# A change to a kernel

A Trainium2 kernel in raw Bass. Each change is traced through the code before it is run; then its result is given, and at the end why.

## The inputs

From the reference program:

~~~python
kernel_name = 'mk_xattn_ffn_d2_seqx_r8_e1b8ba'
~~~

The reference program's inputs, by name, type and shape:

~~~text
x: float32 [8, 128, 128]
ctx_1024: float32 [8, 120, 128]
L0_xattn_Wq: float32 [128, 128]
L0_xattn_bq: float32 [128]
L0_xattn_Wk: float32 [128, 128]
L0_xattn_bk: float32 [128]
L0_xattn_Wv: float32 [128, 128]
L0_xattn_bv: float32 [128]
L0_xattn_Wo: float32 [128, 128]
L0_xattn_bo: float32 [128]
L0_ffn_w_gate: float32 [512, 128]
L0_ffn_w_up: float32 [512, 128]
L0_ffn_w_down: float32 [128, 512]
L1_xattn_Wq: float32 [128, 128]
L1_xattn_bq: float32 [128]
L1_xattn_Wk: float32 [128, 128]
L1_xattn_bk: float32 [128]
L1_xattn_Wv: float32 [128, 128]
L1_xattn_bv: float32 [128]
L1_xattn_Wo: float32 [128, 128]
L1_xattn_bo: float32 [128]
L1_ffn_W1: float32 [512, 128]
L1_ffn_b1: float32 [512]
L1_ffn_W2: float32 [128, 512]
L1_ffn_b2: float32 [128]
L1_ffn_scale: float32 []
~~~

## The kernel

This version passes the check below. Parts that the changes do not touch are left out, as marked.

~~~python
from contextlib import ExitStack
import numpy as np
import concourse.bass as bass
from concourse import mybir
ALU = mybir.AluOpType
ACT = mybir.ActivationFunctionType
AX = mybir.AxisListType
F32 = mybir.dt.float32
F16 = mybir.dt.float16
BF16 = mybir.dt.bfloat16
B, S, D = 8, 128, 128
KK = 120
H, HD = 16, 8
L = 2
R = 32
G = H * R // 128
PER = H // G
LG = L * G
VW = HD + 1
VP = 2 * VW
INNER = 512
NC = INNER // 128
SCALE = 1.0 / float(np.sqrt(HD))
EPS = 1e-5
BIAS16 = 0x4200
ROUND = 1.5 * 2.0 ** 23 + BIAS16
# ... lines 27 to 32 stand in the diff
KVO = 4
KP = 3 * R + PER
KF = 2
# ... lines 36 to 38 left out
NP = 8
# ... lines 40 to 49 stand in the diff
        def ps(name, shape, dt=F32):
            return ctx.enter_context(nc.psum_tensor(name, shape, dt))
        def sem(name):
# ... lines 53 to 81 stand in the diff
        vx = sb("vx", [KK, B, L * H, VP])
# ... lines 83 to 87 left out
        xnt = sb("xnt", [128, 2, 128])
        qf = sb("qf", [128, 2, D])
        qx = sb("qx", [128, QR, G, 4, PER * HD], F16)
        qs = sb("qs", [128, QS, G, 128], F16)
        mxn = sb("mxn", [128, 2, 128], F16)
# ... lines 93 to 129 left out
        psA = ps("psA", [128, 2, 512])
        psB = ps("psB", [128, 2, 512])
        psO = ps("psO", [128, 512])
        psTw = ps("psT", [128, 512])
        psT = psTw[:, 0:256].bitcast(F16)
# ... lines 135 to 147 stand in the diff
        d_k1 = [sem(f"d_k1_{c}") for c in range(B // K1S)]
        d_sh = [sem("d_sh0"), sem("d_sh1")]
        s_init, s_kzero0, s_kzero, s_bqs, s_ozero = (sem(n) for n in (
            "s_init", "s_kzero0", "s_kzero", "s_bqs", "s_ozero"))
        s_mzero = sem("s_mzero")
# ... lines 153 to 155 left out
        s_tx, s_xnt, s_q, s_qf, s_qhi, s_qx = (sem(n) for n in (
            "s_tx", "s_xnt", "s_q", "s_qf", "s_qhi", "s_qx"))
        s_qta, s_qsa, s_a, s_max, s_tm, s_sh = (sem(n) for n in (
            "s_qta", "s_qsa", "s_a", "s_max", "s_tm", "s_sh"))
# ... lines 160 to 171 left out
        s_xh, s_xl, s_od, s_eb, s_w1e, s_w2e, s_hp, s_ht, s_y1 = (sem(n) for n in (
            "s_xh", "s_xl", "s_od", "s_eb", "s_w1e", "s_w2e", "s_hp", "s_ht", "s_y1"))
        s_fzero = sem("s_fzero")
        MAIN = range(1, 11)
        SECOND = range(11, 17)
        LAST = range(17, L * B + 13)
        def at(step, j, *args, n=L * B):
            if 0 <= j < n:
                step(j, *args)
# ... lines 181 to 199 stand in the diff
                sp.dma_start(hsel[:, :], half_sel).then_inc(d_b1, 16)
            def send_even(b):
                sp.wait_ge(s_xl, b + 1)
# ... lines 203 to 212 left out
            def send_kf(b, i0, i1):
                sp.wait_ge(s_kzero0, 1)
                sp.wait_ge(s_kfl, G * (b + 1))
                sp.wait_ge(s_kfh, G * (b + 1))
                for i in range(i0, i1):
                    sp.dma_start(kbd[i:3 * R:PER, i, :, b, :], kf[i:3 * R:PER, b, :, :]).then_inc(d_kf[b], 16)
# ... lines 219 to 228 left out
            def send_k1(c, part):
# ... lines 230 to 236 left out
                for i in range(PER):
                    sp.dma_start(kbd[part * R + i:part * R + R:PER, i, :, b0:b1, :],
                                 (kl if part == 1 else kh)[R * i:R * (i + 1), 1, b0 * KK:b1 * KK]).then_inc(d_k1[c], 16)
            def send_shift(j):
                sp.wait_ge(s_sh, j + 1)
# ... lines 242 to 253 stand in the diff
            send_k0(1, 0, 0, 4)
            send_shift(2)
# ... lines 256 to 301 left out
        def _(pool):
# ... lines 303 to 306 left out
            def zero_vx():
                pool.memset(vx[:, :, :, VP - 1:VP].rearrange("p b h r -> p (b h) r"), 1.0).then_inc(s_vz, 1)
                pool.memset(vx[:, :, :, 0:VW].rearrange("p b h r -> p (b h) r"), 0.0).then_inc(s_vz, 1)
                pool.memset(ones[:, :], 1.0).then_inc(s_vz, 1)
            def zero_kbd(c):
                b0, b1 = K0[c]
# ... lines 313 to 328 stand in the diff
                pool.tensor_copy(qx[:, j % QR, :, 0:2, :],
                                 q.unsqueeze(2).to_broadcast([128, G, 2, PER * HD])).then_inc(s_qhi, 1)
            def rstd(k):
                pool.wait_ge(s_ve, k + 1)
                if k == 0:
                    pool.wait_ge(s_init, 1)
                if RS <= k < L * B + RS:
                    pool.wait_ge(s_qf, k - RS + 1)
                elif k >= L * B + RS:
                    pool.wait_ge(s_xn, k - L * B - RS + 1)
                pool.tensor_tensor(rs[:, k % RS:k % RS + 1], ve[:, k % 2:k % 2 + 1], mhalf[:, :],
                                   ALU.pow).then_inc(s_rs, 1)
# ... lines 341 to 362 left out
            def add_bias(k):
# ... lines 364 to 369 left out
                col = (BI_O, BI_O + D, BI_2)[k // B]
# ... lines 371 to 378 stand in the diff
                add_bias(2 * B + b)
# ... lines 380 to 387 left out
            def part_odd(b):
# ... lines 389 to 392 left out
                if b >= 2:
# ... lines 394 to 411 stand in the diff
            rstd(4)
            add_bias(0)
            hi_q(3)
# ... lines 415 to 494 left out
            for t in LAST:
                at(hi_xn, t - 16, n=B)
                at(add_bias1, t - 15, n=B)
                at(rstd1, t - 15, n=B)
# ... lines 499 to 518 stand in the diff
                act.wait_ge(s_wr, 1)
                act.wait_ge(s_init, 4)
                for w in range(3):
# ... lines 522 to 548 stand in the diff
                act.wait_ge(s_kfl, G * (b + 1))
                act.wait_ge(s_kfh, G * (b + 1))
                for i in range(i0, i1):
                    act.dma_start(kbd[i:3 * R:PER, i, :, b, :], kf[i:3 * R:PER, b, :, :]).then_inc(d_kf[b], 16)
            def send_k0(c, part, i0, i1):
# ... lines 554 to 558 left out
                    act.wait_ge(s_kh, c + 1)
# ... lines 560 to 568 stand in the diff
                    act.wait_ge(s_vz, 3)
                act.copy(vx[:, b, :, VW:VW + HD], psO[0:KK, 0:256].rearrange("p (h d) -> p h d", d=HD)).then_inc(s_vx, 1)
            def copy_qsa(j):
                act.wait_ge(s_qta, j + 1)
                if j >= QS:
                    act.wait_ge(s_b, G * (j - QS + 1))
                act.copy(qs[:, j % QS, :, :], psT[:, :].rearrange("p (g s) -> p g s", g=G)).then_inc(s_qsa, 1)
            def exp(j, g):
                u = G * j + g
                act.wait_ge(s_b, u + 1)
                if u >= PR:
                    act.wait_ge(s_pv, u - PR + 1)
                act.activation(pt[:, u % PR, :], psB[0:KK, u % 2, :], ACT.Exp).then_inc(s_exp, 1)
# ... lines 582 to 633 left out
            def send_odd(b):
                act.wait_ge(s_xl, b + 1)
                act.wait_ge(s_xh, 2 * (b + 1))
# ... lines 637 to 675 stand in the diff
            copy_ot(0)
            copy_qsa(3)
            exp(1, 2)
            exp(1, 3)
            for t in MAIN:
# ... lines 681 to 687 stand in the diff
# ... lines 688 to 694 left out
                at(exp, t + 1, 3)
            for t in SECOND:
# ... lines 697 to 703 stand in the diff
                at(copy_ot, t)
                at(exp, t + 1, 1)
                at(exp, t + 1, 2)
# ... lines 707 to 712 left out
        def _(dve):
# ... lines 714 to 720 stand in the diff
                if k < B:
                    dve.wait_ge(d_x0 if b < 2 else d_x1, 16)
                else:
                    dve.wait_ge(s_x2 if k < 2 * B else s_x3, b + 1)
                dve.bn_stats(st[:, k % 2, :], x[:, b, :]).then_inc(s_st, 1)
                dve.wait_ge(s_st, k + 1)
                if k >= 2 * B + 2:
                    dve.wait_ge(s_xn, k - 2 * B - 1)
                dve.bn_aggr(mv[:, k % 2, :], st[:, k % 2, :]).then_inc(s_mv, 1)
                dve.wait_ge(s_mv, k + 1)
                if k >= 2:
                    dve.wait_ge(s_rs, k - 1)
                dve.tensor_scalar(ve[:, k % 2:k % 2 + 1], mv[:, k % 2, 1:2], EPS, None, ALU.add).then_inc(s_ve, 1)
# ... lines 734 to 746 left out
            def lo_k(ly, c):
# ... lines 748 to 750 left out
                dve.scalar_tensor_tensor(out=kl[:, ly, b0 * KK:b1 * KK], in0=psK[:, 0:(b1 - b0) * KK],
                                         scalar=kb[:, ly:ly + 1], in1=kh[:, ly, b0 * KK:b1 * KK],
                                         op0=ALU.add, op1=ALU.subtract).then_inc(s_kl, 1)
            def lo_k1(c):
# ... lines 755 to 768 stand in the diff
                dve.wait_ge(d_bias, 16)
                dve.tensor_tensor(bias[:, BI_O:BI_O + L * D], psO[:, 0:L * D], bias[:, BI_O:BI_O + L * D],
# ... lines 771 to 782 stand in the diff
            def row_max(j, g):
                u = G * j + g
                dve.wait_ge(s_a, u + 1)
                if j >= 2 and g == 0:
                    dve.wait_ge(s_tm, j - 1)
                dve.tensor_reduce(mxn[:, j % 2, g:H:G],
                                  psA[:, u % 2, 0:PER * KK].rearrange("p (i k) -> p i k", i=PER),
# ... lines 790 to 797 stand in the diff
# ... lines 798 to 910 left out
            def outer_weights(b):
# ... lines 912 to 914 left out
                dve.scalar_tensor_tensor(out=w2e[:, b % 2, :, :],
# ... lines 916 to 918 left out
                                         op0=ALU.mult, op1=ALU.add).then_inc(s_w2e, 1)
            def stats1(b):
                stats(2 * B + b)
# ... lines 922 to 928 stand in the diff
                                  rs[:, (L * B + b) % RS:(L * B + b) % RS + 1], ALU.subtract, ALU.mult).then_inc(s_xn, 1)
            def norm_ffn(b):
# ... lines 931 to 933 left out
                dve.tensor_scalar(xr[:, b % 2, :], x[:, b, :], fmv[:, b % 2, 0:1], frs[:, b % 2:b % 2 + 1],
# ... lines 935 to 977 stand in the diff
# ... lines 978 to 1020 left out
        def _(pe):
            read = {"psA0": None, "psA1": None, "psO": (s_ozero, 1), "psT": None, "psK": None, "psX": None}
            def take(bank, reader, count):
                if read[bank]:
                    pe.wait_ge(*read[bank])
                read[bank] = (reader, count)
            def project_k(ly, c):
# ... lines 1028 to 1035 left out
                pe.matmul(psK[:, 0:(b1 - b0) * KK], watt[:, ly * D:(ly + 1) * D], ctxt[:, b0 * KK:b1 * KK],
                          start=True, stop=True).then_inc(s_k, 1)
            def project_k1(c):
# ... lines 1039 to 1091 stand in the diff
                take("psO", s_bo, 1)
                for ly in range(L):
                    mm = pe.matmul(psO[:, ly * D:(ly + 1) * D], bvb[:, ly, :],
# ... lines 1095 to 1101 stand in the diff
                for g in range(G):
                    mm = pe.transpose(psT[:, g * 128:(g + 1) * 128],
                                      qx[:, j % QR, g, :, :].rearrange("p c n -> p (c n)"),
                                      i16[:, :])
                mm.then_inc(s_qta, 1)
# ... lines 1107 to 1122 stand in the diff
                                pe.wait_ge(d_k0[c], 16 * 3 * PER)
# ... lines 1124 to 1134 stand in the diff
                              maska[:, :].unsqueeze(1).to_broadcast([128, PER, KK]), start=True, stop=False)
                pe.matmul(psA[:, u % 2, 0:PER * KK], qs[0:KP, j % QS, g, :], kbd[:, :, g, b, :],
                          start=ly == 1, stop=True).then_inc(s_a, 1)
            def pass_b(j, g):
# ... lines 1139 to 1151 stand in the diff
                              skip_group_check=True)
                for i in range(PER):
                    mm = pe.matmul(psB[0:KK, u % 2, i * 128:(i + 1) * 128],
                                   kbd[:, i, g, b, :], qs[0:KP, j % QS, g, :],
                                   start=ly == 1, stop=True, skip_group_check=ly == 0)
                mm.then_inc(s_b, 1)
# ... lines 1158 to 1218 left out
            def pair_weights(b):
# ... lines 1220 to 1223 left out
                take(banks[1][0], s_w2e, b + 1)
                pe.matmul(banks[0][1], od[:, b % 2, 0, :], ev[:, b % 2, :], start=True, stop=True)
# ... lines 1226 to 1232 stand in the diff
                else:
                    pe.wait_ge(s_ht, NC * (b - 1))
                for c in range(NC):
                    mm = pe.matmul(psB[:, b % 2, c * 128:(c + 1) * 128], w1e[:, b % 2, c * 128:(c + 1) * 128],
                                   xnt[:, k % 2, :], start=True, stop=True)
                mm.then_inc(s_hp, 1)
            def outer(b):
                pe.wait_ge(s_w2e, b + 1)
                take("psX", s_x4, b + 1)
                for c in range(NC):
                    pe.wait_ge(s_ht, NC * b + c + 1)
                    mm = pe.matmul(psX[:, :], ht[:, b % 2, c, :], w2e[:, b % 2, c, :],
                                   start=c == 0, stop=c == NC - 1)
# ... lines 1246 to 1294 stand in the diff
            values(0, 3)
            pass_a(2, 1)
            for t in MAIN:
# ... lines 1298 to 1315 left out
                at(values, t, 1)
# ... lines 1317 to 1323 stand in the diff
                at(turn_qa, t + 2)
# ... lines 1325 to 1340 left out
                at(values, t, 2)
# ... lines 1342 to 1348 stand in the diff
                at(outer, t - 17, n=B)
                at(turn_xn1, t - 14, n=B)
def kernel(**inputs):
# ... lines 1352 to 1361 left out
    mask = _np.where(keys > rows, -1e30, 0.0).astype(_ml.bfloat16)[ORDER]
    eye = _np.eye(128, dtype=_np.float32)
    paired = _np.arange(D).reshape(G // 2, 2, PER, HD).transpose(0, 2, 1, 3).reshape(D)
# ... lines 1365 to 1388 stand in the diff
    arrays, args = {}, []
# ... lines 1390 to 1392 left out
        args.append(nc.dram_tensor(name, v.shape, _mybir.dt.from_np(v.dtype), kind="ExternalInput").ap())
# ... lines 1394 to 1397 left out
~~~

## The check

Each version is built for the chip and then run in the instruction-level simulator with its race detector on. The run must end, and the outputs must be finite and agree with the reference within bounds. A version can fail by a data race, a semaphore race, a deadlock, NaN or inf, wrong values, a read of memory that it has not written, or a refusal by the build. The simulator fills memory that was never written with NaN and refuses most reads of bytes that still belong to an earlier tile.

## Change 1, to the kernel above

~~~diff
--- before.py
+++ after.py
@@ -27,6 +27,7 @@
 TINY = 1e-5
 QMAX = 127.0
 QR = 2
+QV = 1
 QS = 4
 RS = 4
 PR = 6
@@ -40,10 +41,14 @@
 PAIRS = [(a, half) for a in range(NC) for half in range(2)]
 ORDER = [1 + 2 * a + 2 * NC * half for a, half in PAIRS] + [2 + 2 * a + 2 * NC * half for a, half in PAIRS]
 ORDER += [t for t in range(S) if t not in ORDER]
-W_KV, W_Q, W_O = 0, 512, 768
-BI_Q, BI_O, BI_2, BI_S = 0, 256, 512, 640
-BI_N = 641
-def build(nc, x_in, ctx_t, w_kf, w_att, w_ffn0, w_ffn1, bias_row, b1_col, id32, mask_a, mask_b, bias_k, bias_v, k_one, half_sel, out):
+W_Q, W_O = 512, 640
+BI_Q, BI_O, BI_2, BI_S = 0, 128, 384, 512
+BI_N = 513
+KI_B, KI_C = D, D + 6
+QI_W, QI_B, QI_X = D, 2 * D, 3 * D
+CI_A, CI_M, CI_V, CI_S = 0, KK // 2, KK // 2 + 64, KK // 2 + 66
+CI_N = CI_S + PER
+def build(nc, x_in, k_in, q_in, c_in, w_att, w_ffn0, w_ffn1, bias_row, b1_col, k_one, half_sel, out):
     with ExitStack() as ctx:
         def sb(name, shape, dt=F32):
             return ctx.enter_context(nc.sbuf_tensor(name, shape, dt))
@@ -53,29 +58,29 @@
             return ctx.enter_context(nc.semaphore(name))
         x = sb("x", [128, B, D])
         xb = sb("xb", [128, B, D])
-        ctxt = sb("ctxt", [128, B * KK])
-        watt = sb("watt", [128, 1024])
+        ki = sb("ki", [128, KI_C + B * KK])
+        wkf, kb, ctxt = ki[:, 0:D].rearrange("p (g n) -> p g n", g=G), ki[:, KI_B:KI_C], ki[:, KI_C:KI_C + B * KK]
+        qi = sb("qi", [128, QI_X + B * S])
+        i32, wq0, bq0, xt = qi[:, 0:D], qi[:, QI_W:QI_B], qi[:, QI_B:QI_X], qi[:, QI_X:QI_X + B * S]
+        ci = sb("ci", [128, CI_N])
+        maska, maskb = ci[:, CI_A:CI_M].bitcast(BF16), ci[0:KK, CI_M:CI_V].bitcast(BF16)
+        bvc, sel = ci[:, CI_V:CI_S], ci[0:KP, CI_S:CI_N]
+        watt = sb("watt", [128, 896])
         wf0 = sb("wf0", [128, 3, INNER])
         wf1 = sb("wf1", [128, 2, INNER])
         bias = sb("bias", [128, BI_N])
         b1c = sb("b1c", [128, NC])
-        i32 = sb("i32", [128, 128])
         i16 = sb("i16", [128, 128], F16)
         ibf = sb("ibf", [128, 128], BF16)
-        maska = sb("maska", [128, KK], BF16)
-        maskb = sb("maskb", [KK, 128], BF16)
         ones = sb("ones", [128, 128])
         mhalf = sb("mhalf", [128, 1])
         magic = sb("magic", [128, 1])
         nmagic = sb("nmagic", [128, 1])
         bqs = sb("bqs", [128, L * D])
         cen = sb("cen", [128, 128])
-        wkf = sb("wkf", [128, G, 3 * R])
         wqc = sb("wqc", [128, L * D])
-        bvc = sb("bvc", [128, L])
         bvb = sb("bvb", [128, L, D])
-        kb = sb("kb", [128, L + G])
-        kf = sb("kf", [3 * R, KF, G, KK], F16)
+        kf = sb("kf", [KP, KF, G, KK], F16)
         kh = sb("kh", [128, L, B * KK], F16)
         kl = sb("kl", [128, L, B * KK], F16)
         kbd = sb("kbd", [KP, PER, G, B, KK], F16)
@@ -135,13 +140,14 @@
         psK = ps("psK", [128, 512])
         psX = ps("psX", [128, 128])
         warm = sb("warm", [128, INNER], BF16)
-        d_x0, d_x1, d_ctx0, d_ctx1, d_wkf, d_wkv, d_wq, d_wo, d_bq, d_bias, d_i32, d_maska, d_maskb, d_kb, d_bvc = (
-            sem(n) for n in ("d_x0", "d_x1", "d_ctx0", "d_ctx1", "d_wkf", "d_wkv", "d_wq", "d_wo", "d_bq", "d_bias",
-                             "d_i32", "d_maska", "d_maskb", "d_kb", "d_bvc"))
+        scr = sb("scr", [128, 1])
+        d_x0, d_x1, d_xt0, d_xt1, d_ki, d_ctx1, d_qi, d_ci, d_wkv, d_wo, d_bias = (sem(n) for n in (
+            "d_x0", "d_x1", "d_xt0", "d_xt1", "d_ki", "d_ctx1", "d_qi", "d_ci", "d_wkv", "d_wo", "d_bias"))
+        s_qv, s_qvh, s_kxd, s_kxa, s_kxp, s_kone = (sem(n) for n in ("s_qv", "s_qvh", "s_kxd", "s_kxa", "s_kxp", "s_kone"))
         s_warm, s_vz, s_cen, s_cq, s_wqc, s_id, s_bvb, s_vb, s_bo = (sem(n) for n in (
             "s_warm", "s_vz", "s_cen", "s_cq", "s_wqc", "s_id", "s_bvb", "s_vb", "s_bo"))
         d_wf0, d_wf1, d_b1, d_out = sem("d_wf0"), sem("d_wf1"), sem("d_b1"), sem("d_out")
-        d_kone0, d_kone1 = sem("d_kone0"), sem("d_kone1")
+        d_kone = sem("d_kone")
         d_kf = [sem(f"d_kf{b}") for b in range(KF)]
         s_kf, s_kfh, s_kfl = (sem(n) for n in ("s_kf", "s_kfh", "s_kfl"))
         d_k0 = [sem(f"d_k0_{c}") for c in range(len(K0))]
@@ -181,19 +187,16 @@
         block = ctx.enter_context(nc.Block())
         @block.sync
         def _(sp):
-            xv = x_in.rearrange("b s d -> s b d")
-            def ones_of(b0, b1):
-                return k_one[:, :, b0 * KK:b1 * KK]
-            sp.dma_start(ctxt[:, 0:KF * KK], ctx_t[:, 0:KF * KK]).then_inc(d_ctx0, 16)
-            sp.dma_start(x[:, 0:2, :], xv[:, 0:2, :]).then_inc(d_x0, 16)
-            sp.dma_start(watt[:, W_Q:W_O], w_att[:, W_Q:W_O]).then_inc(d_wq, 16)
-            sp.dma_start(maska[:, :], mask_a).then_inc(d_maska, 16)
-            sp.dma_start(kbd[3 * R:KP, :, :, 0:KF, :].rearrange("p i g b k -> p (i g) (b k)"), ones_of(0, KF)).then_inc(d_kone0, 16)
-            sp.dma_start(ctxt[:, KF * KK:B * KK], ctx_t[:, KF * KK:B * KK]).then_inc(d_ctx1, 16)
+            sp.dma_start(ki[:, 0:KI_C + KK], k_in[:, 0:KI_C + KK]).then_inc(d_ki, 16)
+            sp.dma_start(x[:, 0:2, :].rearrange("p b d -> p (b d)"), x_in[:, 0:2 * D]).then_inc(d_x0, 16)
+            sp.dma_start(ci[:, :], c_in).then_inc(d_ci, 16)
+            sp.dma_start(ki[:, KI_C + KK:KI_C + B * KK], k_in[:, KI_C + KK:KI_C + B * KK]).then_inc(d_ctx1, 16)
             def load_x():
-                sp.dma_start(x[:, 2:B, :], xv[:, 2:B, :]).then_inc(d_x1, 16)
+                sp.dma_start(x[:, 2:B, :].rearrange("p b d -> p (b d)"), x_in[:, 2 * D:B * D]).then_inc(d_x1, 16)
+            def load_ones():
+                sp.dma_start(kbd[3 * R:KP, :, :, 1:B, :].rearrange("p i g b k -> p (i g) (b k)"), k_one).then_inc(d_kone, 16)
             def load_wo():
-                sp.dma_start(watt[:, W_O:1024], w_att[:, W_O:1024]).then_inc(d_wo, 16)
+                sp.dma_start(watt[:, W_Q:896], w_att[:, W_Q:896]).then_inc(d_wo, 16)
             def load_ffn1():
                 sp.dma_start(wf1[:, :, :], w_ffn1.rearrange("p (a n) -> p a n", a=2)).then_inc(d_wf1, 16)
                 sp.dma_start(b1c[:, :], b1_col).then_inc(d_b1, 16)
@@ -242,12 +245,11 @@
                 if j >= QS:
                     sp.wait_ge(s_qsa, j + 1)
                 sp.dma_start(qs[3 * R:KP, j % QS, :, :], sht[:, j % 2, :]).then_inc(d_sh[j % 2], 16)
+            load_ones()
             load_x()
-            send_kf(0, 0, 2)
+            send_kf(1, 0, 2)
+            load_wo()
             send_k0(0, 0, 0, 4)
-            load_wo()
-            send_kf(1, 0, 2)
-            send_shift(0)
             send_k0(0, 2, 0, 4)
             send_k0(0, 1, 0, 4)
             send_shift(1)
@@ -313,16 +315,14 @@
                 pool.memset(kbd[0:3 * R, :, :, b0:b1, :].rearrange("p i g b k -> p (i g) (b k)").bitcast(F32),
                             0.0).then_inc(s_kzero, 1)
             def center():
-                pool.wait_ge(d_i32, 16)
+                pool.wait_ge(d_qi, 16)
                 pool.tensor_scalar(cen[:, :], i32[:, :], 1.0 / D, None, ALU.subtract).then_inc(s_cen, 1)
             def identities():
-                pool.wait_ge(d_i32, 16)
+                pool.wait_ge(d_qi, 16)
                 pool.tensor_copy(i16[:, :], i32[:, :]).then_inc(s_id, 1)
                 pool.tensor_copy(ibf[:, :], i32[:, :]).then_inc(s_id, 1)
             def hi_q(j):
                 pool.wait_ge(s_qf, j + 1)
-                if j == 0:
-                    pool.wait_ge(s_init, 4)
                 if j >= QR:
                     pool.wait_ge(s_qta, j - QR + 1)
                 q = qf[:, j % 2, :].rearrange("p (g n) -> p g n", g=G)
@@ -371,8 +371,14 @@
                 pool.tensor_tensor(xb[:, b, :], x[:, b, :], bias[:, col:col + D], ALU.add).then_inc(s_xb, 1)
             def split_q(j):
                 q = qf[:, j % 2, :].rearrange("p (g n) -> p g n", g=G)
-                pool.wait_ge(s_qhi, j + 1)
+                pool.wait_ge(s_qhi, j - QV + 1)
                 pool.tensor_tensor(qx[:, j % QR, :, 2, :], q, qx[:, j % QR, :, 0, :], ALU.subtract).then_inc(s_qx, 1)
+            def spread_kp(g):
+                pool.wait_ge(d_ci, 16)
+                pool.wait_ge(s_kone, 1)
+                pool.wait_ge(s_kfl, g + 1)
+                pool.tensor_tensor(kbd[:, :, g, 0, :], kf[:, 0, g, :].unsqueeze(1).to_broadcast([KP, PER, KK]),
+                                   sel[:, :].unsqueeze(2).to_broadcast([KP, PER, KK]), ALU.mult).then_inc(s_kxp, 1)
             def rstd1(b):
                 rstd(2 * B + b)
             def add_bias1(b):
@@ -394,18 +400,17 @@
                     pool.wait_ge(s_eb, b - 1)
                 pool.tensor_tensor(od[0:3 * NP, b % 2, :, :], oa[:, b % 2, :].unsqueeze(1).to_broadcast([3 * NP, 2, D]),
                                    hsel[:, :].unsqueeze(2).to_broadcast([3 * NP, 2, D]), ALU.mult).then_inc(s_od, 1)
-            zero_vx()
             center()
             rstd(0)
+            identities()
+            zero_vx()
+            rstd(1)
+            spread_kp(3)
+            hi_q(1)
+            split_q(1)
             zero_kbd(0)
-            identities()
-            hi_q(0)
-            split_q(0)
-            rstd(1)
             rstd(2)
-            hi_q(1)
             rstd(3)
-            split_q(1)
             hi_q(2)
             split_q(2)
             zero_kbd(1)
@@ -499,20 +504,23 @@
                 at(part_odd, t - 17, n=B)
         @block.scalar
         def _(act):
-            act.dma_start(wkf[:, :, :], w_kf).then_inc(d_wkf, 16)
-            act.dma_start(i32[:, :], id32).then_inc(d_i32, 16)
-            act.dma_start(kb[:, :], bias_k).then_inc(d_kb, 16)
-            act.dma_start(bias[:, BI_Q:BI_O], bias_row[:, BI_Q:BI_O].to_broadcast([128, BI_O - BI_Q])).then_inc(d_bq, 16)
+            act.dma_start(qi[:, 0:QI_B], q_in[:, 0:QI_B]).then_inc(d_qi, 16)
+            act.dma_start(qi[:, QI_B:QI_X + 2 * S], q_in[:, QI_B:QI_X + 2 * S]).then_inc(d_xt0, 16)
+            act.wait_ge(s_init, 1)
+            act.activation(scr[:, :], mhalf[:, :], ACT.Exp)
             def load_wv():
                 act.dma_start(watt[:, 0:W_Q], w_att[:, 0:W_Q]).then_inc(d_wkv, 16)
-            def load_late():
-                act.dma_start(maskb[:, :], mask_b).then_inc(d_maskb, 16)
-                act.dma_start(bvc[:, :], bias_v).then_inc(d_bvc, 16)
+            def load_xt():
+                act.dma_start(qi[:, QI_X + 2 * S:QI_X + B * S], q_in[:, QI_X + 2 * S:QI_X + B * S]).then_inc(d_xt1, 16)
             def load_bias():
-                act.dma_start(bias[:, BI_O:BI_N], bias_row[:, BI_O:BI_N].to_broadcast([128, BI_N - BI_O])).then_inc(
-                    d_bias, 16)
-            def load_ones():
-                act.dma_start(kbd[3 * R:KP, :, :, KF:B, :].rearrange("p i g b k -> p (i g) (b k)"), k_one[:, :, KF * KK:B * KK]).then_inc(d_kone1, 16)
+                act.dma_start(bias[:, :], bias_row).then_inc(d_bias, 16)
+            def spread_ka(g):
+                act.wait_ge(s_kone, 1)
+                act.wait_ge(d_ci, 16)
+                act.wait_ge(s_kfl, g + 1)
+                for i in range(PER):
+                    mm = act.activation(kbd[:, i, g, 0, :], kf[:, 0, g, :], ACT.Copy, scale=sel[:, i:i + 1])
+                mm.then_inc(s_kxa, 1)
             def load_ffn0():
                 act.dma_start(wf0[:, :, :], w_ffn0.rearrange("p (a n) -> p a n", a=3)).then_inc(d_wf0, 16)
             def scale_weights():
@@ -522,27 +530,25 @@
                     act.activation(wtmp[:, w, :], wf0[:, w, :], ACT.Identity, bias=magic[:, :],
                                    scale=wrec[:, w:w + 1]).then_inc(s_wt, 1)
             def copy_xnt(k):
-                act.wait_ge(s_tx, k + 1)
-                if k >= 2:
+                act.wait_ge(s_tx, k - B + 1)
+                if k >= B + 2:
                     act.wait_ge(s_q, min(k - 1, L * B))
                 if k >= 2 * B + 2:
                     act.wait_ge(s_hp, k - 2 * B - 1)
                 act.copy(xnt[:, k % 2, :], psX[:, :] if k < 2 * B else psT[:, 0:256].bitcast(F32)).then_inc(s_xnt, 1)
+            def copy_x1(b):
+                copy_xnt(B + b)
             def hi_k(ly, c):
                 b0, b1 = (K0, K1)[ly][c]
                 n = ly * len(K0) + c
                 act.wait_ge(s_k, n + 1)
-                if n == 0:
-                    act.wait_ge(d_kb, 16)
                 act.activation(kh[:, ly, b0 * KK:b1 * KK], psK[:, 0:(b1 - b0) * KK], ACT.Identity,
                                bias=kb[:, ly:ly + 1], scale=1.0).then_inc(s_kh, 1)
             def hi_k1(c):
                 hi_k(1, c)
             def hi_kf(b, g):
                 act.wait_ge(s_kf, G * b + g + 1)
-                if b == 0 and g == 0:
-                    act.wait_ge(d_kb, 16)
-                act.activation(kf[:, b, g, :], (psA, psB)[g // 2][0:3 * R, g % 2, 0:KK], ACT.Identity,
+                act.activation(kf[0:3 * R, b, g, :], (psA, psB)[b + g // 2 > 0][0:3 * R, g % 2, 0:KK], ACT.Identity,
                                bias=kb[0:3 * R, L + g:L + g + 1], scale=1.0).then_inc(s_kfh, 1)
             def send_kf(b, i0, i1):
                 act.wait_ge(s_kzero0, 1)
@@ -560,9 +566,12 @@
                 for i in range(i0, i1):
                     act.dma_start(kbd[part * R + i:part * R + R:PER, i, :, b0:b1, :],
                                   (kl if part == 1 else kh)[R * i:R * (i + 1), 0, b0 * KK:b1 * KK]).then_inc(d_k0[c], 16)
-            def center_copy():
-                act.wait_ge(s_cq, 1)
-                act.activation(wqc[:, :], psO[:, 0:L * D], ACT.Copy, scale=SCALE).then_inc(s_wqc, 1)
+            def center_copy(ly):
+                act.wait_ge(s_cq, ly + 1)
+                act.activation(wqc[:, ly * D:(ly + 1) * D], psO[:, ly * D:(ly + 1) * D], ACT.Copy, scale=SCALE).then_inc(s_wqc, 1)
+            def shift_first():
+                act.wait_ge(s_tm, 1)
+                act.copy(qs[3 * R:KP, 0, :, :], psT[3 * R:KP, :].rearrange("p (g s) -> p g s", g=G)).then_inc(s_sh, 1)
             def copy_v(b):
                 act.wait_ge(s_v, b + 1)
                 if b == 0:
@@ -637,39 +646,35 @@
                 if b >= 2:
                     act.wait_ge(s_od, b - 1)
                 act.dma_start(oa[:, b % 2, :], xhl[NP:2 * NP, b % 2, 1:4, :]).then_inc(d_oa[b % 2], 16)
+            hi_kf(0, 0)
+            hi_kf(0, 1)
+            center_copy(0)
             load_wv()
-            load_ffn0()
-            load_late()
-            hi_kf(0, 0)
-            copy_xnt(0)
-            center_copy()
-            hi_kf(0, 1)
             hi_kf(0, 2)
             hi_kf(0, 3)
+            spread_ka(1)
+            load_xt()
+            copy_qsa(0)
             hi_kf(1, 0)
-            send_kf(0, 2, 4)
-            copy_xnt(1)
-            hi_k(0, 0)
             hi_kf(1, 1)
-            copy_qsa(0)
-            load_ones()
-            copy_v(0)
             hi_kf(1, 2)
             hi_kf(1, 3)
-            copy_xnt(2)
+            load_bias()
             send_kf(1, 2, 4)
+            copy_qsa(1)
+            copy_v(0)
+            shift_first()
+            hi_k(0, 0)
+            load_ffn0()
+            exp(0, 0)
+            exp(0, 1)
+            copy_qsa(2)
+            center_copy(1)
             copy_v(1)
-            copy_qsa(1)
-            copy_xnt(3)
-            load_bias()
-            exp(0, 0)
-            copy_qsa(2)
+            exp(0, 2)
+            exp(0, 3)
+            hi_k(0, 1)
             scale_weights()
-            exp(0, 1)
-            exp(0, 2)
-            copy_xnt(4)
-            hi_k(0, 1)
-            exp(0, 3)
             copy_ov(0)
             exp(1, 0)
             exp(1, 1)
@@ -681,7 +686,7 @@
                 at(copy_up, t - 2, n=B)
                 at(hi_k1, t - 2, n=2)
                 at(copy_ov, t)
-                at(copy_xnt, t + 4)
+                at(copy_x1, t - 4, n=B)
                 at(copy_v, t + 1, n=B)
                 at(exp, t + 1, 0)
                 at(copy_qsa, t + 3)
@@ -697,7 +702,7 @@
                 at(copy_xnt1, t - 15, n=B)
                 at(copy_ov, t)
                 at(send_odd, t - 13, n=B)
-                at(copy_xnt, t + 4)
+                at(copy_x1, t - 4, n=B)
                 at(copy_qsa, t + 3)
                 at(exp, t + 1, 0)
                 at(gelu, t - 16, n=B)
@@ -714,7 +719,8 @@
             dve.memset(warm[:, :], 1.0).then_inc(s_warm, 1)
             dve.memset(psO[:, :], 0.0).then_inc(s_ozero, 1)
             dve.memset(mxn[:, :, :].rearrange("p a n -> p (a n)").bitcast(F32), 0.0).then_inc(s_mzero, 1)
-            dve.memset(kbd[0:3 * R, :, :, 0:KF, :].rearrange("p i g b k -> p (i g) (b k)").bitcast(F32),
+            dve.memset(kf[3 * R:KP, 0, :, :], 1.0).then_inc(s_kone, 1)
+            dve.memset(kbd[0:3 * R, :, :, 1:KF, :].rearrange("p i g b k -> p (i g) (b k)").bitcast(F32),
                        0.0).then_inc(s_kzero0, 1)
             def stats(k):
                 b = k % B
@@ -755,14 +761,31 @@
                 lo_k(1, c)
             def lo_kf(b, g):
                 dve.wait_ge(s_kfh, G * b + g + 1)
-                dve.scalar_tensor_tensor(out=kf[R:2 * R, b, g, :], in0=(psA, psB)[g // 2][R:2 * R, g % 2, 0:KK],
+                dve.scalar_tensor_tensor(out=kf[R:2 * R, b, g, :], in0=(psA, psB)[b + g // 2 > 0][R:2 * R, g % 2, 0:KK],
                                          scalar=kb[R:2 * R, L + g:L + g + 1], in1=kf[R:2 * R, b, g, :],
                                          op0=ALU.add, op1=ALU.subtract).then_inc(s_kfl, 1)
-            def scale_bq():
-                dve.wait_ge(d_bq, 16)
-                dve.tensor_scalar(bqs[:, :], bias[:, BI_Q:BI_Q + L * D], SCALE, None, ALU.mult).then_inc(s_bqs, 1)
+            def scale_bq(ly):
+                dve.wait_ge(*((d_xt0, 16), (d_bias, 16))[ly])
+                dve.tensor_scalar(bqs[:, ly * D:(ly + 1) * D], (bq0[:, :], bias[:, BI_Q:BI_Q + D])[ly], SCALE, None,
+                                  ALU.mult).then_inc(s_bqs, 1)
+            def spread_kd(g):
+                dve.wait_ge(d_ci, 16)
+                dve.wait_ge(s_kone, 1)
+                dve.wait_ge(s_kfl, g + 1)
+                dve.tensor_tensor(kbd[:, :, g, 0, :], kf[:, 0, g, :].unsqueeze(1).to_broadcast([KP, PER, KK]),
+                                  sel[:, :].unsqueeze(2).to_broadcast([KP, PER, KK]), ALU.mult).then_inc(s_kxd, 1)
+            def hi_qv(j):
+                dve.wait_ge(s_qf, j + 1)
+                dve.wait_ge(s_init, 4)
+                q = qf[:, j % 2, :].rearrange("p (g n) -> p g n", g=G)
+                dve.tensor_copy(qx[:, j % QR, :, 0:2, :],
+                                q.unsqueeze(2).to_broadcast([128, G, 2, PER * HD])).then_inc(s_qvh, 1)
+            def split_qv(j):
+                q = qf[:, j % 2, :].rearrange("p (g n) -> p g n", g=G)
+                dve.wait_ge(s_qvh, j + 1)
+                dve.tensor_tensor(qx[:, j % QR, :, 2, :], q, qx[:, j % QR, :, 0, :], ALU.subtract).then_inc(s_qv, 1)
             def spread_bv():
-                dve.wait_ge(d_bvc, 16)
+                dve.wait_ge(d_ci, 16)
                 dve.tensor_copy(bvb[:, :, :], bvc[:, :].unsqueeze(2).to_broadcast([128, L, D])).then_inc(s_bvb, 1)
             def output_bias():
                 dve.wait_ge(s_vb, 1)
@@ -771,12 +794,14 @@
                                   ALU.add).then_inc(s_bo, 1)
             def scale_q(j):
                 ly = j // B
-                if j == 0:
-                    dve.wait_ge(s_bqs, 1)
+                if j % B == 0:
+                    dve.wait_ge(s_bqs, ly + 1)
                 dve.wait_ge(s_q, j + 1)
                 dve.wait_ge(s_rs, j + 1)
-                if j >= 2:
-                    dve.wait_ge(s_qx, j - 1)
+                if 2 <= j < QV + 2:
+                    dve.wait_ge(s_qv, j - 1)
+                elif j >= 2:
+                    dve.wait_ge(s_qx, j - 1 - QV)
                 dve.scalar_tensor_tensor(out=qf[:, j % 2, :], in0=psX[:, :], scalar=rs[:, j % RS:j % RS + 1],
                                          in1=bqs[:, ly * D:(ly + 1) * D], op0=ALU.mult,
                                          op1=ALU.add).then_inc(s_qf, 1)
@@ -790,8 +815,8 @@
                                   AX.X, ALU.max, negate=True).then_inc(s_max, 1)
             def copy_shift(j):
                 dve.wait_ge(s_tm, j + 1)
-                if j >= 2:
-                    dve.wait_ge(d_sh[j % 2], 16 * (j // 2))
+                if j >= 3:
+                    dve.wait_ge(d_sh[j % 2], 16 * ((j - 1) // 2))
                 dve.tensor_copy(sht[:, j % 2, :], psT[0:H, 0:128]).then_inc(s_sh, 1)
             def divide(j):
                 o = psK[:, 0:256].rearrange("p (n v) -> p n v", v=R)
@@ -922,7 +947,7 @@
             def norm1(b):
                 dve.wait_ge(s_rs, L * B + b + 1)
                 if b >= 2:
-                    dve.wait_ge(s_tx, L * B + b - 1)
+                    dve.wait_ge(s_tx, B + b - 1)
                     dve.wait_ge(s_xl, b - 1)
                     dve.wait_ge(s_xh, 2 * (b - 1))
                 dve.tensor_scalar(xn[:, b % 2, :], x[:, b, :], mv[:, b % 2, 0:1],
@@ -935,43 +960,47 @@
                                   ALU.subtract, ALU.mult).then_inc(s_xr, 1)
             def residual1(b):
                 residual(2 * B + b)
+            lo_kf(0, 0)
             stats(0)
-            stats(1)
-            scale_bq()
-            lo_kf(0, 0)
             lo_kf(0, 1)
+            spread_kd(0)
+            scale_bq(0)
             lo_kf(0, 2)
+            spread_kd(2)
             lo_kf(0, 3)
             scale_q(0)
+            hi_qv(0)
+            split_qv(0)
+            stats(1)
             lo_kf(1, 0)
-            stats(2)
-            spread_bv()
+            lo_kf(1, 1)
+            lo_kf(1, 2)
+            lo_kf(1, 3)
+            row_max(0, 0)
+            row_max(0, 1)
             scale_q(1)
-            lo_kf(1, 1)
-            stats(3)
-            row_max(0, 0)
-            lo_kf(1, 2)
-            row_max(0, 1)
-            lo_kf(1, 3)
             row_max(0, 2)
             row_max(0, 3)
+            stats(2)
             lo_k(0, 0)
-            copy_shift(0)
             scale_q(2)
+            stats(3)
+            row_max(1, 0)
+            row_max(1, 1)
+            spread_bv()
+            row_max(1, 2)
+            row_max(1, 3)
+            copy_shift(1)
             weight_means()
             stats(4)
             weight_scales()
-            row_max(1, 0)
-            row_max(1, 1)
             output_bias()
-            row_max(1, 2)
-            row_max(1, 3)
             stats(5)
-            copy_shift(1)
             scale_q(3)
             clip_weights()
             lo_k(0, 1)
             row_max(2, 0)
+            scale_bq(1)
             for t in MAIN:
                 at(lo_k1, t - 3, n=2)
                 at(x_step, t - 2, n=B)
@@ -1039,53 +1068,64 @@
                 project_k(1, c)
             def project_kf(b, g):
                 if b == 0 and g == 0:
-                    pe.wait_ge(d_ctx0, 16)
-                    pe.wait_ge(d_wkf, 16)
-                if g < 2:
-                    take(f"psA{g}", s_kfl, G * b + g + 1)
+                    pe.wait_ge(d_ki, 16)
+                if b == 1 and g == 0:
+                    pe.wait_ge(d_ctx1, 16)
+                if b == 0 and g < 2:
+                    take(f"psA{g}", s_kfl, g + 1)
                 elif b > 0:
-                    pe.wait_ge(s_kfl, G * (b - 1) + g + 1)
-                pe.matmul((psA, psB)[g // 2][0:3 * R, g % 2, 0:KK], wkf[:, g, :], ctxt[:, b * KK:(b + 1) * KK],
-                          start=True, stop=True).then_inc(s_kf, 1)
+                    pe.wait_ge(s_kfl, g + 3)
+                for c in range(3):
+                    mm = pe.matmul((psA, psB)[b + g // 2 > 0][R * c:R * c + R, g % 2, 0:KK], wkf[:, g, :], ctxt[:, b * KK:(b + 1) * KK],
+                                   start=True, stop=True)
+                mm.then_inc(s_kf, 1)
             def project_v(b):
                 if b == 0:
                     pe.wait_ge(d_wkv, 16)
-                    pe.wait_ge(d_ctx0, 16)
-                if b == KF:
+                    pe.wait_ge(d_ki, 16)
+                if b == 1:
                     pe.wait_ge(d_ctx1, 16)
                 take("psO", s_vx, b + 1)
                 pe.matmul(psO[0:KK, 0:256], ctxt[:, b * KK:(b + 1) * KK], watt[:, 2 * D:4 * D],
                           start=True, stop=True).then_inc(s_v, 1)
             def turn_xn(k):
                 b = k % B
-                if k < B:
-                    pe.wait_ge(d_x0 if b < 2 else d_x1, 16)
-                    pe.wait_ge(d_i32, 16)
-                elif k < L * B:
+                if k < L * B:
                     pe.wait_ge(s_x2, b + 1)
                 else:
                     pe.wait_ge(s_xn, b + 1)
-                take("psX" if k < 2 * B else "psT", s_xnt, k + 1)
+                take("psX" if k < 2 * B else "psT", s_xnt, k - B + 1)
                 pe.transpose(psX[:, :] if k < 2 * B else psT[:, 0:256].bitcast(F32),
                              x[:, b, :] if k < 2 * B else xn[:, b % 2, :], i32[:, :]).then_inc(s_tx, 1)
+            def turn_x1(b):
+                turn_xn(B + b)
             def project_q(j):
-                if j == 0:
-                    pe.wait_ge(s_wqc, 1)
-                pe.wait_ge(s_xnt, j + 1)
+                if j % B == 0:
+                    pe.wait_ge(s_wqc, j // B + 1)
+                if j < B:
+                    if j == 0:
+                        pe.wait_ge(d_xt0, 16)
+                    if j == 2:
+                        pe.wait_ge(d_xt1, 16)
+                else:
+                    pe.wait_ge(s_xnt, j - B + 1)
                 take("psX", s_qf, j + 1)
                 c = (j // B) * D
-                pe.matmul(psX[:, :], xnt[:, j % 2, :], wqc[:, c:c + D], start=True, stop=True).then_inc(s_q, 1)
+                pe.matmul(psX[:, :], xt[:, j * S:(j + 1) * S] if j < B else xnt[:, j % 2, :], wqc[:, c:c + D], start=True, stop=True).then_inc(s_q, 1)
             def warm_up(k, n):
                 if k == 0:
                     pe.wait_ge(s_warm, 1)
-                    pe.wait_ge(s_ozero, 1)
                 for _ in range(n):
-                    pe.matmul(psO[:, :], warm[:, 0:128], warm[:, :], start=True, stop=True)
-            def center_q():
-                pe.wait_ge(d_wq, 16)
-                pe.wait_ge(s_cen, 1)
-                take("psO", s_wqc, 1)
-                pe.matmul(psO[:, 0:L * D], cen[:, :], watt[:, W_Q:W_Q + L * D], start=True, stop=True).then_inc(s_cq, 1)
+                    pe.matmul(psTw[:, :], warm[:, 0:128], warm[:, :], start=True, stop=True)
+            def center_q(ly):
+                if ly == 0:
+                    pe.wait_ge(d_qi, 16)
+                    pe.wait_ge(s_cen, 1)
+                else:
+                    pe.wait_ge(d_wo, 16)
+                take("psO", s_wqc, ly + 1)
+                pe.matmul(psO[:, ly * D:(ly + 1) * D], cen[:, :], wq0[:, :] if ly == 0 else watt[:, W_Q:W_Q + D],
+                          start=True, stop=True).then_inc(s_cq, 1)
             def value_bias():
                 pe.wait_ge(d_wo, 16)
                 pe.wait_ge(s_bvb, 1)
@@ -1095,7 +1135,10 @@
                                    watt[:, W_O + ly * D:W_O + (ly + 1) * D], start=True, stop=True)
                 mm.then_inc(s_vb, 1)
             def turn_qa(j):
-                pe.wait_ge(s_qx, j + 1)
+                if j < QV:
+                    pe.wait_ge(s_qv, j + 1)
+                else:
+                    pe.wait_ge(s_qx, j - QV + 1)
                 if j == 0:
                     pe.wait_ge(s_id, 2)
                 take("psT", s_qsa, j + 1)
@@ -1107,16 +1150,22 @@
             def turn_m(j):
                 pe.wait_ge(s_max, G * (j + 1))
                 take("psT", s_sh, j + 1)
+                if j == 1:
+                    pe.wait_ge(s_mzero, 1)
                 if j == 0:
-                    pe.wait_ge(s_mzero, 1)
-                pe.transpose(psT[:, 0:128], mxn[:, j % 2, :], i16[:, :]).then_inc(s_tm, 1)
+                    for g in range(G):
+                        mm = pe.transpose(psT[3 * R:KP, g * 128:(g + 1) * 128], mxn[:, 0, g:H:G], i16[:, :])
+                    mm.then_inc(s_tm, 1)
+                else:
+                    pe.transpose(psT[:, 0:128], mxn[:, j % 2, :], i16[:, :]).then_inc(s_tm, 1)
             def pass_a(j, g):
                 ly, b, u = j // B, j % B, G * j + g
                 lg = ly * G + g
                 if g == 0:
                     pe.wait_ge(s_qsa, j + 1)
-                    if ly == 0 and b < KF:
-                        pe.wait_ge(d_kf[b], 16 * PER)
+                    if j == 1:
+                        pe.wait_ge(d_kf[1], 16 * PER)
+                        pe.wait_ge(d_kone, 16)
                     if ly == 0:
                         for c, (b0, b1) in enumerate(K0):
                             if b0 == b:
@@ -1124,11 +1173,9 @@
                     elif b % K1S == 0:
                         pe.wait_ge(d_k1[b // K1S], 16 * 3 * PER)
                     if j == 0:
-                        pe.wait_ge(d_maska, 16)
-                        pe.wait_ge(s_id, 2)
-                        pe.wait_ge(d_kone0, 16)
-                    if j == KF:
-                        pe.wait_ge(d_kone1, 16)
+                        pe.wait_ge(d_ci, 16)
+                if j == 0:
+                    pe.wait_ge(*((s_kxd, 1), (s_kxa, 1), (s_kxd, 2), (s_kxp, 1))[g])
                 take(f"psA{u % 2}", s_max, u + 1)
                 if ly == 0:
                     pe.matmul(psA[:, u % 2, 0:PER * KK], ibf[:, :],
@@ -1139,13 +1186,14 @@
                 ly, b, u = j // B, j % B, G * j + g
                 lg = ly * G + g
                 if g == 0:
-                    pe.wait_ge(d_sh[j % 2], 16 * (j // 2 + 1))
                     if j == 0:
-                        pe.wait_ge(d_maskb, 16)
+                        pe.wait_ge(s_sh, 1)
+                    else:
+                        pe.wait_ge(d_sh[j % 2], 16 * ((j + 1) // 2))
                 if u >= 2:
                     pe.wait_ge(s_exp, u - 1)
                 else:
-                    pe.wait_ge(s_kfl, G * (KF - 1) + 2 + u + 1)
+                    pe.wait_ge(s_kfl, G + 2 + u + 1)
                 if ly == 0:
                     pe.matmul(psB[0:KK, u % 2, :], ibf[0:KK, 0:KK],
                               maskb[:, :].unsqueeze(1).to_broadcast([KK, PER, 128]), start=True, stop=True,
@@ -1226,7 +1274,7 @@
                 pe.matmul(banks[1][1], od[:, b % 2, 1, :], ev[:, b % 2, :], start=True, stop=True).then_inc(s_eb, 1)
             def inner(b):
                 k = 2 * B + b
-                pe.wait_ge(s_xnt, k + 1)
+                pe.wait_ge(s_xnt, k - B + 1)
                 pe.wait_ge(s_w1e, b + 1)
                 if b < 2:
                     pe.wait_ge(s_exp, G * L * B)
@@ -1246,49 +1294,46 @@
                 mm.then_inc(s_y1, 1)
             def turn_xn1(b):
                 turn_xn(2 * B + b)
-            warm_up(0, 5)
+            warm_up(0, 4)
             project_kf(0, 0)
             project_kf(0, 1)
-            center_q()
-            turn_xn(0)
+            center_q(0)
             project_kf(0, 2)
             project_kf(0, 3)
+            project_q(0)
             project_kf(1, 0)
-            project_q(0)
             project_kf(1, 1)
             project_kf(1, 2)
-            turn_xn(1)
+            project_kf(1, 3)
+            warm_up(1, 2)
+            turn_qa(0)
+            pass_a(0, 0)
+            project_q(1)
+            pass_a(0, 1)
+            project_v(0)
+            pass_a(0, 2)
+            turn_qa(1)
+            pass_a(0, 3)
             project_k(0, 0)
-            project_kf(1, 3)
-            turn_qa(0)
-            project_v(0)
-            project_q(1)
-            pass_a(0, 0)
-            pass_a(0, 1)
-            pass_a(0, 2)
-            turn_xn(2)
-            pass_a(0, 3)
+            turn_m(0)
+            pass_b(0, 0)
+            pass_a(1, 0)
+            pass_b(0, 1)
             project_q(2)
+            pass_a(1, 1)
+            turn_qa(2)
+            pass_b(0, 2)
+            pass_a(1, 2)
+            pass_b(0, 3)
+            pass_a(1, 3)
+            center_q(1)
             project_v(1)
-            turn_m(0)
-            turn_qa(1)
-            turn_xn(3)
             value_bias()
-            pass_a(1, 0)
+            turn_m(1)
             weight_sums()
-            pass_b(0, 0)
-            turn_qa(2)
             project_q(3)
-            pass_a(1, 1)
-            pass_b(0, 1)
-            pass_a(1, 2)
-            pass_a(1, 3)
-            pass_b(0, 2)
             project_k(0, 1)
-            turn_m(1)
             values(0, 0)
-            pass_b(0, 3)
-            turn_xn(4)
             values(0, 1)
             values(0, 2)
             pass_a(2, 0)
@@ -1317,7 +1362,7 @@
                 at(values, t, 2)
                 at(values, t, 3)
                 at(pass_a, t + 2, 0)
-                at(turn_xn, t + 4)
+                at(turn_x1, t - 4, n=B)
                 at(pass_a, t + 2, 1)
                 at(project_v, t + 1, n=B)
             for t in SECOND:
@@ -1342,7 +1387,7 @@
                 at(values, t, 3)
                 at(pass_a, t + 2, 1)
                 at(turn_xn1, t - 14, n=B)
-                at(turn_xn, t + 4)
+                at(turn_x1, t - 4, n=B)
             for t in LAST:
                 at(inner, t - 16, n=B)
                 at(pair_weights, t - 15, n=B)
@@ -1365,24 +1410,28 @@
     heads = _np.arange(D).reshape(G, PER, HD)
     turned = heads.transpose(1, 2, 0).reshape(D)
     asked = heads.transpose(0, 2, 1).reshape(D)
+    consts = _np.zeros((128, CI_N), _np.float32)
+    consts[:, CI_A:CI_M] = mask.view(_np.float32)
+    consts[0:KK, CI_M:CI_V] = _np.ascontiguousarray(mask.T).view(_np.float32)
+    consts[:, CI_V:CI_S] = _np.stack([a[f"L{l}_xattn_bv"][paired] for l in range(L)], axis=1)
+    consts[0:KP, CI_S:CI_N] = _np.arange(KP)[:, None] % PER == _np.arange(PER)[None, :]
     data = {
-        "x_in": a["x"][:, ORDER, :],
-        "ctx_t": a["ctx_1024"].transpose(2, 0, 1).reshape(D, B * KK),
-        "w_kf": _np.tile(a["L0_xattn_Wk"].T[:, asked].reshape(D, G, 1, R), (1, 1, 3, 1)).reshape(D, G, 3 * R),
+        "x_in": a["x"][:, ORDER, :].transpose(1, 0, 2).reshape(S, B * D),
+        "k_in": _np.concatenate([a["L0_xattn_Wk"].T[:, asked],
+            _np.stack([a[f"L{l}_xattn_bk"][turned] for l in range(L)], axis=1),
+            _np.tile(a["L0_xattn_bk"][heads.transpose(2, 1, 0).reshape(R, G)], (4, 1)),
+            a["ctx_1024"].transpose(2, 0, 1).reshape(D, B * KK)], axis=1),
+        "q_in": _np.concatenate([eye, a["L0_xattn_Wq"].T[:, asked], _np.tile(a["L0_xattn_bq"][asked], (128, 1)),
+            a["x"][:, ORDER, :].transpose(2, 0, 1).reshape(D, B * S)], axis=1),
+        "c_in": consts,
         "w_att": _np.concatenate([a[f"L{l}_xattn_Wk"].T[:, turned] for l in range(L)] + [a[f"L{l}_xattn_Wv"].T for l in range(L)]
-            + [a[f"L{l}_xattn_Wq"].T[:, asked] for l in range(L)] + [a[f"L{l}_xattn_Wo"].T[paired] for l in range(L)], axis=1),
+            + [a["L1_xattn_Wq"].T[:, asked]] + [a[f"L{l}_xattn_Wo"].T[paired] for l in range(L)], axis=1),
         "w_ffn0": _np.concatenate([a["L0_ffn_w_gate"].T, a["L0_ffn_w_up"].T, chunks(a["L0_ffn_w_down"].T)], axis=1),
         "w_ffn1": _np.concatenate([a["L1_ffn_W1"].T, chunks(a["L1_ffn_W2"].T)], axis=1),
-        "bias_row": _np.concatenate([a[f"L{l}_xattn_bq"][asked] for l in range(L)] + [a[f"L{l}_xattn_bo"] for l in range(L)]
-            + [a["L1_ffn_b2"], a["L1_ffn_scale"].reshape(1)])[None, :],
+        "bias_row": _np.tile(_np.concatenate([a["L1_xattn_bq"][asked]] + [a[f"L{l}_xattn_bo"] for l in range(L)]
+            + [a["L1_ffn_b2"], a["L1_ffn_scale"].reshape(1)])[None, :], (128, 1)),
         "b1_col": a["L1_ffn_b1"].reshape(NC, 128).T,
-        "id32": eye,
-        "mask_a": mask,
-        "mask_b": mask.T,
-        "bias_k": _np.concatenate([_np.stack([a[f"L{l}_xattn_bk"][turned] for l in range(L)], axis=1),
-            _np.tile(a["L0_xattn_bk"][heads.transpose(2, 1, 0).reshape(R, G)], (4, 1))], axis=1),
-        "bias_v": _np.stack([a[f"L{l}_xattn_bv"][paired] for l in range(L)], axis=1),
-        "k_one": _np.repeat(_np.eye(PER, dtype=_np.float16), G * B * KK, axis=1).reshape(PER, PER * G, B * KK),
+        "k_one": _np.repeat(_np.eye(PER, dtype=_np.float16), G * (B - 1) * KK, axis=1).reshape(PER, PER * G, (B - 1) * KK),
         "half_sel": _np.array([[half == h for h in range(2)] for _, half in PAIRS for _ in range(3)], _np.float32),
     }
     nc = _bacc.Bacc("TRN2", target_bir_lowering=False, num_devices=1)
~~~

### Trace

1. The hunks, in order.
- Constants: `QV = 1`; new offsets for `watt`, `bias`, `ki`, `qi`, `ci`.
- Buffers: `ki`, `qi`, `ci` become packed views; `kf` grows to KP = 100 rows; `scr` is added.
- Semaphores: loads are merged; `s_qv`, `s_qvh`, `s_kxd`, `s_kxa`, `s_kxp`, `s_kone` and `d_kone` are added.
- SP: packed loads, with `send_kf(0,..)` and `send_shift(0)` gone.
- Pool: `spread_kp`, shifted `s_qhi` counts, a new startup order.
- ACT: packed loads, `scr` Exp, `spread_ka`, `copy_x1`, `center_copy(ly)`, `shift_first`, new `hi_kf` banks and order.
- DVE: `kf` ones, `lo_kf` banks, `spread_kd`, `hi_qv`, `split_qv`, `scale_bq(ly)`, new shift counts and order.
- PE: `project_kf` as three matmuls on new banks, `turn_x1`, `project_q` from `xt`, warm-up in `psTw`, `center_q(ly)`, a split `turn_m(0)`, new order.
- Host: packed arrays.

2. Packed shapes. H=16 and R=32 give G=4, PER=4, KP=100. `k_in` is 128 + 2 + 4 + 960 columns, matching `KI_C = D + 6`. `q_in` is 128·3 + 1024, matching `QI_X + B * S`. `w_att` is 256 + 256 + 128 + 256 = 896. `bias_row` is 128 + 256 + 128 + 1 = 513. In `ci`, CI_M=60, CI_V=124, CI_S=126 and CI_N=130; 64 fp32 words read as 128 bf16, the width of `maskb`. The dictionary order equals the `build` arguments. Shapes close.

3. Does the spread give the old contents of `kbd` at b=0? `sel[p, i]` is 1 where p % 4 == i, which matches `kbd[i:3*R:PER, i]`. Rows 96 to 99 of `kf` hold 1.0 from the memset under `s_kone`, so row 96+i has ones in block i, as the old `k_one` had. `pass_a(0, g)` waits for (s_kxd,1), (s_kxa,1), (s_kxd,2), (s_kxp,1), which the spreads of groups 0, 1, 2, 3 raise. The memset of `kbd` covers b=1, and `k_one` covers its rows from b=1 onward. Closed.

4. Do the shift of block 0 and the counts agree? `turn_m(0)` puts `mxn[s, g+4i]` at `psT[96+i, g*128+s]`. The old DMA laid head h = 4i+g at partition 96+i, group g, so they match. `send_shift(1)` gives d_sh[1] = 16, and `pass_b(1)` waits for 16·(2//2) = 16. `pass_b(4)` waits for d_sh[0] ≥ 32, met by shifts 2 and 4. `copy_shift(3)` waits for 16. `s_sh` is raised by ACT and then by DVE: `turn_qa(2)` waits through `take("psT", ...)` for s_sh ≥ 1 before `turn_m(1)` lets `copy_shift(1)` run, so the increments are ordered.

5. Query splitting. `hi_qv(0)`/`split_qv(0)` raise s_qvh and s_qv to 1. `hi_q(1)` raises s_qhi to 1, and `split_q(1)` waits for j − QV + 1 = 1. `scale_q(2)` waits s_qv ≥ 1 and `scale_q(3)` waits s_qx ≥ 1, the last readers of their `qf` slots. `hi_q(1)` has lost no ordering on the initial memsets: it waits s_qf ≥ 2, and DVE passed `dve.wait_ge(s_init, 4)` before `scale_q(1)`.

6. Transposes of x. `copy_x1(b)` and `turn_x1(b)` run with k from 8 to 15. At k=10 ACT waits s_q ≥ 9, the read of `xnt` slot 0 by `project_q(8)`. `norm1(2)` waits s_tx ≥ 9, which is `turn_xn(16)`. The counts hold.

7. Banks of `project_kf`. The selector `(psA, psB)[b + g // 2 > 0]` puts (0,0), (0,1) in psA banks 0 and 1; (0,2), (0,3) in psB banks 0 and 1; then (1,0), (1,1) and (1,2), (1,3) again in psB banks 0 and 1. The three matmuls per call land at partitions 0, 32, 64 with 32 columns each. The Trainium skill's PSUM page states that a first matmul clears bits only on the quadrants it writes, so the later starts leave the earlier parts alone.

8. Which waits protect the bank reuse? For b=1 the code takes `elif b > 0: pe.wait_ge(s_kfl, g + 3)`.
- (1,0) waits s_kfl ≥ 3, raised by `lo_kf(0,2)`.
- (1,1) waits ≥ 4, raised by `lo_kf(0,3)`.
- (1,2) waits ≥ 5, raised by `lo_kf(1,0)`.
- (1,3) waits ≥ 6, raised by `lo_kf(1,1)`.
Each names the right last reader. In the old mapping (1,2) needed only `G*(b-1)+g+1` = 3, so the new mapping makes `project_kf(1,2)` depend on the consumers of `project_kf(1,0)`.

9. Can those consumers run before PE reaches (1,2)? `lo_kf(1,0)` starts with `dve.wait_ge(s_kfh, G * b + g + 1)`, that is s_kfh ≥ 5. Calls (0,0) to (0,3) of `hi_kf` raise s_kfh to 4; the fifth increment is `hi_kf(1,0)`. The new ACT order is:
`hi_kf(0,0)`, `hi_kf(0,1)`, `center_copy(0)`, `load_wv()`, `hi_kf(0,2)`, `hi_kf(0,3)`, `spread_ka(1)`, `load_xt()`, `copy_qsa(0)`, `hi_kf(1,0)`.
So `copy_qsa(0)` stands in front of it, and it begins `act.wait_ge(s_qta, j + 1)`, that is s_qta ≥ 1.

10. Who raises s_qta first? `mm.then_inc(s_qta, 1)` in `turn_qa(0)`, on PE. The new PE order is:
`project_q(0)`, `project_kf(1,0)`, `project_kf(1,1)`, `project_kf(1,2)`, `project_kf(1,3)`, `warm_up(1,2)`, `turn_qa(0)`.
PE is therefore held at `project_kf(1,2)` on s_kfl ≥ 5 before it can issue `turn_qa(0)`. The cycle is:
- PE `project_kf(1,2)` waits for DVE `lo_kf(1,0)`;
- DVE `lo_kf(1,0)` waits for ACT `hi_kf(1,0)`;
- ACT `hi_kf(1,0)` is behind `copy_qsa(0)`;
- ACT `copy_qsa(0)` waits for PE `turn_qa(0)`, which is behind `project_kf(1,2)`.

11. Could anything else satisfy a link? In the printed code s_kfl is raised only by `lo_kf`, s_kfh only by `hi_kf`, and s_qta only by `turn_qa`. The engine streams are in order, and a wait holds what follows it; the one reordering the Trainium skill grants PE is a weight load pulled ahead, not a matmul or transpose passing a waiting one. Does everything before the cycle proceed? `center_q(0)` needs d_qi and s_cen; `project_q(0)` needs s_wqc = 1 from `center_copy(0)`, ahead of the stuck place; DVE `scale_q(0)` gets s_q = 1 and rs(0), then `hi_qv(0)`, `split_qv(0)`, `stats(1)`. All three engines reach the cycle with s_kfl = 4, s_kfh = 4, s_qta = 0.

12. Remaining places. Pool stops in turn, since `hi_q(1)` needs s_qf ≥ 2 from `scale_q(1)`. SP stops at `send_kf(1,0,2)`, which needs s_kfl ≥ 8. `center_q(1)` and `project_v(1)` alternate correctly on `psO` through `take`, and `pass_b(0,0)` waits s_kfl ≥ 7, the right reader of psB bank 0. The SBUF growth is near 3 KiB and the full total cannot be formed.

13. Weighing. No race or bad value shows before the stop, and every data layout checked agrees. The three-engine cycle depends on issue order and counts only, so it is met on every schedule, early in startup and before any output. The forecast is a deadlock with PE at `project_kf(1,2)`, DVE at `lo_kf(1,0)` and ACT at `copy_qsa(0)`.

Verdict before the run: it deadlocks (chance of passing: 3 in 100).

### Result

The version deadlocked.

~~~text
DeadlockException: Deadlock detected!
simulate(): machine quiescent with 49 timeline(s) still parked — deadlock:
  core 0 I-1334: parked on SemWait { wait: SyncWait { sync_type: semaphore, id: 134, ant_name: Some("s_kfh"), wait_mode: sem_ge_imm, wait_value: Some(5), wait_reg: None }, receive_overhead_ns: 7 }
  core 0 I-2402: parked on SemWait { wait: SyncWait { sync_type: semaphore, id: 135, ant_name: Some("s_kfl"), wait_mode: sem_ge_imm, wait_value: Some(5), wait_reg: None }, receive_overhead_ns: 29 }
[cut]
~~~

## Why change 1 failed

Another version passed the same check. Against the failing version:

~~~diff
--- before.py
+++ after.py
@@ -181,6 +181,8 @@
         MAIN = range(1, 11)
         SECOND = range(11, 17)
         LAST = range(17, L * B + 13)
+        def kf_bank(b, g):
+            return ((psA[:, 0, :], psA[:, 1, :], psB[:, 0, :], psB[:, 1, :]), (psB[:, 0, :], psB[:, 1, :], psK[:, :], psO[:, :]))[b][g]
         def at(step, j, *args, n=L * B):
             if 0 <= j < n:
                 step(j, *args)
@@ -548,7 +550,7 @@
                 hi_k(1, c)
             def hi_kf(b, g):
                 act.wait_ge(s_kf, G * b + g + 1)
-                act.activation(kf[0:3 * R, b, g, :], (psA, psB)[b + g // 2 > 0][0:3 * R, g % 2, 0:KK], ACT.Identity,
+                act.activation(kf[0:3 * R, b, g, :], kf_bank(b, g)[0:3 * R, 0:KK], ACT.Identity,
                                bias=kb[0:3 * R, L + g:L + g + 1], scale=1.0).then_inc(s_kfh, 1)
             def send_kf(b, i0, i1):
                 act.wait_ge(s_kzero0, 1)
@@ -761,7 +763,7 @@
                 lo_k(1, c)
             def lo_kf(b, g):
                 dve.wait_ge(s_kfh, G * b + g + 1)
-                dve.scalar_tensor_tensor(out=kf[R:2 * R, b, g, :], in0=(psA, psB)[b + g // 2 > 0][R:2 * R, g % 2, 0:KK],
+                dve.scalar_tensor_tensor(out=kf[R:2 * R, b, g, :], in0=kf_bank(b, g)[R:2 * R, 0:KK],
                                          scalar=kb[R:2 * R, L + g:L + g + 1], in1=kf[R:2 * R, b, g, :],
                                          op0=ALU.add, op1=ALU.subtract).then_inc(s_kfl, 1)
             def scale_bq(ly):
@@ -1073,10 +1075,12 @@
                     pe.wait_ge(d_ctx1, 16)
                 if b == 0 and g < 2:
                     take(f"psA{g}", s_kfl, g + 1)
+                elif b > 0 and g < 2:
+                    pe.wait_ge(s_kfl, g + 3)
                 elif b > 0:
-                    pe.wait_ge(s_kfl, g + 3)
+                    take(('psK', 'psO')[g - 2], s_kfl, G + g + 1)
                 for c in range(3):
-                    mm = pe.matmul((psA, psB)[b + g // 2 > 0][R * c:R * c + R, g % 2, 0:KK], wkf[:, g, :], ctxt[:, b * KK:(b + 1) * KK],
+                    mm = pe.matmul(kf_bank(b, g)[R * c:R * c + R, 0:KK], wkf[:, g, :], ctxt[:, b * KK:(b + 1) * KK],
                                    start=True, stop=True)
                 mm.then_inc(s_kf, 1)
             def project_v(b):
@@ -1193,7 +1197,7 @@
                 if u >= 2:
                     pe.wait_ge(s_exp, u - 1)
                 else:
-                    pe.wait_ge(s_kfl, G + 2 + u + 1)
+                    pe.wait_ge(s_kfl, G + u + 1)
                 if ly == 0:
                     pe.matmul(psB[0:KK, u % 2, :], ibf[0:KK, 0:KK],
                               maskb[:, :].unsqueeze(1).to_broadcast([KK, PER, 128]), start=True, stop=True,
~~~

The change put (1,0), (1,1), (1,2) and (1,3) of `project_kf` all in the two banks of `psB`, through `[b + g // 2 > 0]`. So `pe.wait_ge(s_kfl, g + 3)` makes `project_kf(1, 2)` wait for s_kfl ≥ 5, which `lo_kf(1, 0)` raises. That waits for s_kfh ≥ 5, from `hi_kf(1, 0)`. On ACT `copy_qsa(0)` stands before it and needs s_qta ≥ 1, from `turn_qa(0)`, which PE issues only after `project_kf(1, 2)`. The counts stay at 4, 4 and 0.

I-1334, on s_kfh ≥ 5, is likely `lo_kf(1, 0)`; I-2402, on s_kfl ≥ 5, likely `project_kf(1, 2)`. The ACT wait is not among the printed lines.

The rule comes from the code: waits closing a cycle over in-order streams. In the first kernel `project_kf(1, 2)` needed only s_kfl ≥ 3.

`kf_bank` moves (1,2) and (1,3) to `psK` and `psO`; `take(('psK', 'psO')[g - 2], ...)` then waits on nothing and on s_wqc ≥ 1, already met. PE reaches `turn_qa(0)`. The `hi_kf` and `lo_kf` reads follow the banks, and `pass_b` waits for s_kfl ≥ 5 and 6, the new last readers of `psB`. This is a cure.

A chip would hang too (not run): the Trainium skill makes ScalarE and VectorE strict FIFO, lets TensorE pull only weight loads ahead, and lists unsatisfiable waits as a cause of hangs.

The trace in hindsight. Steps 8 to 10 decided it: the wait value 5, `copy_qsa(0)` before `hi_kf(1,0)`, and `turn_qa(0)` after `project_kf(1,2)`. Both printed waits carry the values derived there, and step 11's counts of 4, 4 and 0 recount correctly.



Step 11's statement of who raises s_kfl, s_kfh and s_qta covers printed lines only; the deadlock agrees with it. The result shows nothing about the later counts in steps 4 and 6, but the passing version keeps those lines. The space question in step 12 is settled as far as this build reached simulation.

To carry over. When tiles are remapped onto fewer PSUM banks and engine streams are reordered together, follow each reuse wait through its readers and check that nothing queued ahead of those readers needs work that the waiting engine issues later.
